# A change to a kernel

A Trainium2 kernel in raw Bass. Each change is traced through the code before it is run; then its result is given, and at the end why.

## The inputs

The reference program's inputs, by name, type and shape:

~~~text
x: float32 [8, 512, 512]
ctx_512: float32 [8, 64, 128]
L0_xattn_Wq: float32 [512, 512]
L0_xattn_Wkv_expand: float32 [1024, 128]
L0_xattn_Wout: float32 [512, 512]
L0_ffn_router_w: float32 [8, 512]
L0_ffn_wg: float32 [8, 512, 256]
L0_ffn_wu: float32 [8, 512, 256]
L0_ffn_wd: float32 [8, 256, 512]
L0_ffn_sg_w: float32 [512, 256]
L0_ffn_sg_b: float32 [256]
L0_ffn_su_w: float32 [512, 256]
L0_ffn_su_b: float32 [256]
L0_ffn_sd_w: float32 [256, 512]
L0_ffn_sd_b: float32 [512]
~~~

## The kernel

This version passes the check below. Parts that the changes do not touch are left out, as marked.

~~~python
import concourse.bass as bass
from concourse import mybir
from contextlib import ExitStack
F32 = mybir.dt.float32
F16 = mybir.dt.float16
I32 = mybir.dt.int32
U32 = mybir.dt.uint32
ALU = mybir.AluOpType
ACT = mybir.ActivationFunctionType
AX = mybir.AxisListType
P = 128
B, S, H = 8, 512, 512
NH, HD = 16, 32
SK, L = 64, 128
E, I = 8, 256
C = H // P
CI = I // P
PAIRS = NH // 2
# ... lines 19 to 22 left out
SLOTS = 2 * T + E - 1
VW = HD + 1
# ... lines 25 to 28 left out
ROUTE_AT = 10
# ... lines 30 to 37 left out
GU = C * 2 * I
WE = GU + CI * H
PIECE = 512
PIECES = WE // PIECE
W_UP = 2.0 ** 14
X_UP = 2.0 ** 11
P_UP = 2.0 ** 14
# ... lines 45 to 53 stand in the diff
    xn_dram = nc.dram_tensor("normed_tokens", [TOKENS, ROW], F32, kind="Internal").ap()
    xT_dram = nc.dram_tensor("normed_turned", [TOKENS, 2 * H], F16, kind="Internal").ap()
    mag_dram = nc.dram_tensor("magnitudes", [E * P * 3], F32, kind="Internal").ap()
    stack = ExitStack()
    with stack:
        def sb(name, shape, dt=F32):
            return stack.enter_context(nc.sbuf_tensor(name, shape, dt))
        def sem(name):
            return stack.enter_context(nc.semaphore(name))
# ... lines 63 to 66 left out
        at = 0
# ... lines 68 to 71 left out
        ctx_sb, wk_sb, wv_sb, wq_raw, wo_raw, sh_raw, r_raw = staged
        ctx_sb = ctx_sb.rearrange("p (b d k) -> p b d k", b=B, d=2)
        w_sh = sb("w_sh", [P, 2, WE], F16)
        w_q = sb("w_q", [P, 2, C * H], F16)
        w_o = sb("w_o", [P, 2, C * H], F16)
        w_r = sb("w_r", [P, 2, C * E], F16)
        sizes = (C * B * SK, B * PAIRS * HD, C * HPC * SK, PAIRS * 2 * VW)
        kv_store = sb("kv_store", [P, sum(sizes)])[:, :]
        k_all, v_all, k_bd, v_bd = [kv_store[:, sum(sizes[:n]):sum(sizes[:n + 1])].bitcast(F16) for n in range(4)]
        k_all = k_all.rearrange("p (v c k) -> p v c k", v=2, c=C)
        v_all = v_all.rearrange("p (v b r d) -> p v b r d", v=2, b=B, r=PAIRS)
# ... lines 83 to 87 left out
        sd_bias = sb("sd_bias", [P, H])
        ident16 = sb("ident16", [P, P], mybir.dt.bfloat16)
        too_late = sb("too_late", [P, SK], mybir.dt.bfloat16)
# ... lines 91 to 98 stand in the diff
        sc = sb("sc", [P, N_SC])
        emag = sb("emag", [P, 3])
        emax = sb("emax", [P, 3])
        epow = sb("epow", [P, E, 2])
# ... lines 103 to 105 left out
        xn1 = sb("xn1", [P, H])
        xn1T = sb("xn1T", [P, 2, C, P], F16)
# ... lines 108 to 123 left out
        mag_rows = sb("mag_rows", [P, P * 3])
# ... lines 125 to 143 left out
        QUADS = T // 4
# ... lines 145 to 167 left out
        GATE_BANK, UP_BANK, DOWN_BANK, XG_BANK, RANK_BANK, HOT_BANK = (5, 7), (2, 3), (0, 1), (4, 6), 4, 6
# ... lines 169 to 173 left out
        psum = stack.enter_context(nc.psum_tensor("psum", [P, 8, 512], F32))
        def bank(n, k=1):
            return psum[:, n:n + k, :].rearrange("p n w -> p (n w)")
        def flat(t4):
            return t4.rearrange("p c q -> p (c q)")
        waits_met = sem("waits_met")
        ctx_in, wq_in, wo_in, wsh_in, bias_in = [sem(n) for n in ("ctx_in", "wq_in", "wo_in", "wsh_in", "bias_in")]
        const_made, const_ready, kv_zeroed = sem("const_made"), sem("const_ready"), sem("kv_zeroed")
        mags_ready, mags_turned, diag_ready, mags_spread, scale_chain, scales_ready = [sem(n) for n in (
            "mags_ready", "mags_turned", "diag_ready", "mags_spread", "scale_chain", "scales_ready")]
        wq_hi, wq_split, wo_split, wsh_split = [sem(n) for n in ("wq_hi", "wq_split", "wo_split", "wsh_split")]
        k_mm, k_hi, k_split, v_mm, v_hi, v_split, k_bd_ready, v_bd_ready = [sem(n) for n in (
            "k_mm", "k_hi", "k_split", "v_mm", "v_hi", "v_split", "k_bd_ready", "v_bd_ready")]
        expert_in, e_mags, e_mags_stored, e_mags_back, e_chain, e_scales_ready, piece_hi, piece_split = [
            sem(n) for n in ("expert_in", "e_mags", "e_mags_stored", "e_mags_back", "e_chain", "e_scales_ready",
                             "piece_hi", "piece_split")]
# ... lines 190 to 196 left out
        xn1_ready, xn1T_mm, xn1T_hi, xn1T_ready, q_mm, qT_hi, qT_ready = [sem(n) for n in (
# ... lines 198 to 221 left out
        wo_scaled, wsh_scaled = sem("wo_scaled"), sem("wsh_scaled")
# ... lines 223 to 225 left out
        def live(tile):
            return not isinstance(tile, int) or 0 <= tile < T
        def wait(eng, semaphore, value):
            if not isinstance(value, int) or value > 0:
                eng.wait_ge(semaphore, value)
# ... lines 231 to 240 stand in the diff
                step(tile // TPB, tile % TPB)
                if tile > T:
# ... lines 243 to 253 left out
        def ranked(n):
            return n - T if T <= n < ENTRIES else None
# ... lines 256 to 271 stand in the diff
        def _(sp):
            def load_x(tile, j):
                wait(sp, xn1_ready, tile - 1)
                sp.dma_start(x_in[:, j % 2, 0:H], x[bass.ds(tile * P, P), :]).then_inc(xa_loaded[j % 2], 16)
            def load_again(tile, j):
                wait(sp, x1_ready, tile - 1)
                sp.dma_start(x_in[:, 2 + j % 2, 0:H], x[bass.ds(tile * P, P), :]).then_inc(xr_loaded[j % 2], 16)
# ... lines 279 to 290 stand in the diff
                if live(tile + 1) and not (isinstance(b, int) and (b, j) == (0, 0)):
                    load_x(tile + 1, j + 1)
                if live(t3):
                    load_again(t3, j + 1)
# ... lines 295 to 309 stand in the diff
                    sp.dma_start(xn_dram[bass.ds(t5 * P, P), 0:H], xn2[:, (j + 1) % 2, 0:H]
                                 ).then_inc(xn2_stored[(j + 1) % 2], 16)
                if live(t6):
                    sp.wait_ge(logits_ready, t6 + 1)
                    sp.dma_start(xn_dram[bass.ds(t6 * P, P), H:ROW],
                                 logits[:, bass.ds(t6, 1), :].rearrange("p o e -> p (o e)")).then_inc(logits_stored, 16)
                if live(t5):
# ... lines 317 to 324 stand in the diff
                else:
                    sp.wait_ge((q_mm, scores_mm, av_mm, av_mm)[n], T)
# ... lines 327 to 346 left out
            for d in range(2):
                sp.dma_start(ctx_sb[:, :, d, :], ctxT).then_inc(ctx_in, 16)
            sp.dma_start(wv_sb, wvT).then_inc(ctx_in, 16)
# ... lines 350 to 360 stand in the diff
            with sp.Fori(3, B - 1) as b:
                for j in range(TPB):
# ... lines 363 to 396 left out
        def _(pool):
# ... lines 398 to 414 left out
            def inv_std(which, tile):
# ... lines 416 to 420 left out
                pool.tensor_tensor(rstd[:, which, 1:2], rstd[:, which, 0:1], minus_half[:, :],
                                   ALU.pow).then_inc(ln_pow[which], 1)
                pool.wait_ge(ln_pow[which], tile + 1)
                plain(pool)
                pool.tensor_scalar(rstd[:, which, 2:3], moments[:, which, 0:1], -1.0, rstd[:, which, 1:2],
                                   ALU.mult, ALU.mult).then_inc(ln_rstd[which], 1)
            def low_piece(e, k):
                pool.wait_ge(piece_hi, 2 * (e * PIECES + k + 1))
                plain(pool)
                pool.tensor_tensor(split_piece(e, 1, k), piece[:, :], split_piece(e, 0, k),
                                   ALU.subtract).then_inc(piece_split, 1)
            def low_weights(dst, scaled, start, size, done):
# ... lines 433 to 447 stand in the diff
                    rows = slice(HD * h, HD * h + HD)
                    plain(pool)
                    pool.tensor_copy(k_bd[rows, :, :, h, :], k_all[rows, :, :, bass.ds(b * SK, SK)]).then_inc(k_bd_ready, 1)
                    pool.wait_ge(k_bd_ready, HPC * b + h + 1)
            def batch_values(b):
                for h in range(2):
                    rows = slice(SK * h, SK * h + SK)
# ... lines 455 to 459 left out
            def step(b, j):
                tile = TPB * b + j
                t2, t3, t4, t5 = [tile - n for n in range(2, 6)]
# ... lines 463 to 472 stand in the diff
                    pool.wait_ge(xn2T_hi, 2 * (t5 + 1))
                    if j == 3:
                        wait(pool, v_bd_ready, 2 * (b + 1) if live(t3) else 0)
# ... lines 476 to 480 left out
                if j == 1 and live(t2 + 1):
                    wait(pool, scores_mm, t2 + 1)
# ... lines 483 to 485 left out
                    if live(t5):
                        pool.wait_ge(xn2T_ready, t5 + 1)
                    batch_keys(b)
                if live(t4):
                    inv_std(1, t4)
                    pool.wait_ge(x1_ready, t4 + 1)
                    wait(pool, base_stored, 16 * t4)
                    if isinstance(t4, int) and t4 == 0:
                        pool.wait_ge(bias_in, 32)
# ... lines 495 to 506 stand in the diff
                step(tile // TPB, tile % TPB)
            pool.wait_ge(av_mm, T)
            pool.wait_ge(xn1T_mm, T)
# ... lines 510 to 519 left out
            iota(steps128.rearrange("p (e t) -> p e t", **te), [[0, E], [P, T]], 0, 0)
            iota(iota_p16, [[1, P]], 0, 0)
            iota(iota_s, [[1, SLOTS]], 0, 0)
            iota(iota_s16, [[1, SLOTS]], 0, 0)
# ... lines 524 to 529 stand in the diff
            pool.wait_ge(logits_stored, 16 * T)
            def gather(t):
                wait(pool, y_w_ready, t - 3)
# ... lines 533 to 535 left out
            def add(t):
                pool.wait_ge(y_ready, T + t + 1)
                wait(pool, y_added[t % 2], 16 * (t // 2))
# ... lines 539 to 554 left out
                pool.wait_ge(y_added[i], 16 * ((SLOTS + 1 - i) // 2))
        @block.scalar
# ... lines 557 to 584 stand in the diff
                act.wait_ge(e_scales_ready, e + 1)
                wait(act, piece_split, e * PIECES + k)
                plain(act)
                copy(split_piece(e, 0, k), raw_piece(e, k), esc_now, piece_hi)
                copy(piece[:, :], raw_piece(e, k), esc_now, piece_hi)
            def step(b, j):
                tile = TPB * b + j
                t1, t2, t3, t4, t5, t6 = [tile - n for n in range(1, 7)]
# ... lines 593 to 599 left out
                if live(t5):
                    act.wait_ge(ln_rstd[1], t5 + 1)
                    wait(act, xn2_stored[(j + 1) % 2], 16 * (TPB // 2 * b + (j - 5) // 2))
                    act.activation(xn2[:, (j + 1) % 2, 0:H], x1, ACT.Identity, bias=rstd[:, 1, 2:3],
                                   scale=rstd[:, 1, 1:2]).then_inc(xn2_ready, 1)
                if live(t4):
                    act.wait_ge(attnT_mm, t4 + 1)
                    copy(flat(attnT[:, 0, :, :]), bank(4), 1.0, attnT_hi)
                if live(t3):
# ... lines 609 to 617 stand in the diff
                    copy(flat(xn2T[:, 0, :, :]), bank(6), X_UP, xn2T_hi)
# ... lines 619 to 632 stand in the diff
                if live(t2):
                    act.wait_ge(shifted, t2 + 1)
                    act.activation(probs[:, :, :], probs[:, :, :], ACT.Exp, scale=sc[:, S_EXP:S_EXP + 1]).then_inc(probs_ready, 1)
# ... lines 636 to 641 stand in the diff
                for i in range(4):
                    tok = 4 * quad + i
                    copy(hot_hi[quad % 2][:, :, i, :], hot_hi[quad % 2][:, :, i, :], token_no[:, tok:tok + 1], hot_hi_ready)
            def entry(n):
# ... lines 646 to 655 left out
                if elive(m):
                    wait(act, hid_ready, m)
                    if tm is None:
                        act.wait_ge(gate_mm, m + 1)
                        for o in range(CI):
                            ins = act.activation(silu_g[:, o * P:(o + 1) * P], psum[:, GATE_BANK[m % 2], o * P:(o + 1) * P],
                                                 ACT.Silu, bias=sh_bias[:, o:o + 1], scale=sc[:, S_GU:S_GU + 1])
                        ins.then_inc(silu_ready, 1)
                        act.wait_ge(hid_ready, m + 1)
                        wait(act, down_mm, m - 1)
# ... lines 666 to 671 stand in the diff
                        act.wait_ge(up_mm, m + 1)
                        act.activation(silu_g[:, :], psum[:, GU_BANK[m % 2], 0:I], ACT.Silu, scale=gate_scale_at[:, tm:tm + 1]
# ... lines 674 to 676 left out
        def _(dve):
            links = [0]
            def link(ins):
                links[0] += 1
                ins.then_inc(scale_chain, 1)
# ... lines 682 to 688 stand in the diff
                dve.tensor_scalar(mag_diag[0:n, group - 1, 0:n], ident[0:n, 0:n], mag_max[0:n, group - 1:group], None,
                                  ALU.mult).then_inc(diag_ready, 1)
                dve.wait_ge(mags_spread, group)
                link(dve.tensor_scalar(maxima[:, a:z], psum[:, 6, P:P + n], TINY, None, ALU.max))
                link(dve.tensor_scalar(pow2[:, a:z].bitcast(I32), maxima[:, a:z].bitcast(I32), 0x7F800000, None,
                                       ALU.bitwise_and))
                link(dve.tensor_scalar(inv2[:, a:z].bitcast(I32), pow2[:, a:z].bitcast(I32), -1.0, float(0x7F000000),
                                       ALU.mult, ALU.add))
            def col(table, n):
                return table[:, n:n + 1]
            def low(dst, src, scale, high, done):
                dve.scalar_tensor_tensor(dst, src, scale, high, ALU.mult, ALU.subtract).then_inc(done, 1)
            def first_weights():
                dve.wait_ge(ctx_in, 64)
                magnitude(M_CTX, staged[0])
                magnitude(M_WK, wk_sb)
# ... lines 705 to 743 stand in the diff
                g, inv_g = col(sc, S_BASE), col(sc, S_HID)
                link(dve.tensor_scalar(g.bitcast(I32), col(sc, S_TMP2).bitcast(I32), 0x7F800000, None, ALU.bitwise_and))
                link(dve.tensor_scalar(inv_g.bitcast(I32), g.bitcast(I32), -1.0, float(0x7F000000), ALU.mult, ALU.add))
                link(dve.tensor_scalar(inv_g, inv_g, inv_g, 2.0 ** 13, ALU.mult, ALU.mult))
                link(dve.tensor_scalar(inv_g, inv_g, col(sc, S_GU), None, ALU.mult))
                link(dve.tensor_scalar(sh_bias[:, CI:2 * CI], sh_bias[:, CI:2 * CI], col(inv2, M_GU), X_UP * W_UP,
# ... lines 750 to 756 stand in the diff
            def join_stats(which, tile):
                dve.wait_ge(ln_chain[which], tile + 1)
                plain(dve)
                dve.bn_aggr(moments[:, which, :], stats[:, which, :]).then_inc(ln_var[which], 1)
            def expert_magnitudes(e, n):
                if n == 0:
                    dve.wait_ge(expert_in, 16 * (e + 1))
                    wait(dve, e_mags_stored, 16 * e)
                start, size = ((0, GU // 2), (GU // 2, GU // 2), (GU, WE - GU))[n]
# ... lines 766 to 768 left out
            def expert_scales(e, n):
# ... lines 770 to 788 left out
                if n == 5:
                    dve.tensor_scalar(esc[:, bass.ds(e, 1), :].rearrange("p o n -> p (o n)"), i2, W_UP, None, ALU.mult
                                      ).then_inc(e_scales_ready, 1)
# ... lines 792 to 799 stand in the diff
                if live(tile):
                    join_stats(0, tile)
# ... lines 802 to 808 stand in the diff
                if live(t4):
                    dve.wait_ge(attnT_hi, t4 + 1)
                    dve.tensor_tensor(flat(attnT[:, 1, :, :]), bank(4), flat(attnT[:, 0, :, :]),
# ... lines 812 to 814 left out
                if live(t3):
                    for n in range(2):
                        dve.wait_ge(probsT_hi, 2 * t3 + n + 1)
                        low(probsT_flat[:, 8 * P + 4 * P * n:8 * P + 4 * P * n + 4 * P], bank(n), P_UP,
# ... lines 819 to 827 stand in the diff
                if live(t2):
                    dve.wait_ge(scores_mm, t2 + 1)
                    wait(dve, probsT_mm, 2 * t2)
                    scores = bank(2, 2).rearrange("p (h k) -> p h k", k=SK)
                    dve.tensor_reduce(head_max[:, :], scores, AX.X, ALU.max).then_inc(max_ready, 1)
                if scaled is not None:
                    expert_scales(scaled, 4)
                if live(t2):
# ... lines 836 to 841 stand in the diff
                    wait(dve, x1b_ready, t4)
                    wait(dve, xn2_ready, t4)
                    dve.scalar_tensor_tensor(x1, bank(4), col(sc, S_X1), x_in[:, 2 + j % 2, 0:H], ALU.mult,
# ... lines 845 to 849 left out
                if live(t3):
                    dve.wait_ge(av_mm, t3 + 1)
                    av = psum[:, 0:2, 0:4 * 2 * VW].rearrange("p n (q w) -> p n q w", w=VW)
                    dve.reciprocal(recip[:, :].rearrange("p (n q) -> p n q", n=2), av[:, :, :, HD]).then_inc(recip_ready, 1)
                if live(t4):
                    join_stats(1, t4)
                if live(t3):
                    dve.wait_ge(recip_ready, t3 + 1)
                    wait(dve, attnT_mm, t3)
                    dve.tensor_tensor(attn[:, :, :].rearrange("p (n q) d -> p n q d", n=2), av[:, :, :, 0:HD],
                                      recip[:, :].rearrange("p (n q) -> p n q", n=2)[:, :, :, None].to_broadcast(
                                          [P, 2, NH // 2, HD]), ALU.mult).then_inc(attn_ready, 1)
# ... lines 862 to 868 stand in the diff
                ins.then_inc(route_chain, 1)
                dve.wait_ge(route_chain, route_links[0])
# ... lines 871 to 880 left out
            within, first, lo, hi = [picked[:, n, :, :] for n in (1, 2, 3, 4)]
# ... lines 882 to 1001 left out
            def entry(n):
# ... lines 1003 to 1021 left out
                if elive(m):
                    dve.wait_ge(silu_ready, m + 1)
                    dve.wait_ge(up_mm, m + 1)
                    if tm is None:
                        wait(dve, hidT_ready, m)
                        up = psum[:, UP_BANK[m % 2], 0:I]
                        for o in range(CI):
                            here = slice(o * P, (o + 1) * P)
                            ins = dve.scalar_tensor_tensor(hid[:, here], up[:, here], sh_bias[:, CI + o:CI + o + 1],
# ... lines 1031 to 1059 left out
        def _(pe):
            def transposes(dst, src, n, done):
                for c in range(n):
                    last = pe.transpose(dst[:, c * P:(c + 1) * P], src[:, c * P:(c + 1) * P], ident[:, :])
                last.then_inc(done, 1)
            PASSES = ((0, 0), (0, 1), (1, 0))
            def product(dst, lhsT, rhs, n, done=None):
                for c in range(n):
                    for a, z in PASSES:
                        last = pe.matmul(dst, lhsT(a, c), rhs(z, c), start=(c == 0 and a == z == 0),
                                         stop=(c == n - 1 and a == 1))
                if done is not None:
                    last.then_inc(done, 1)
            def chunks(t4):
# ... lines 1074 to 1103 stand in the diff
                    for c in range(C):
                        for a, z in PASSES:
                            last = pe.matmul(dst[:, o * P:(o + 1) * P], weights(a, c, o), xT[:, z, c, :],
                                             start=(c == 0 and a == z == 0), stop=(c == C - 1 and a == 1))
                last.then_inc(done, 1)
            def step(b, j):
                tile = TPB * b + j
                t1, t2, t3, t4, t5, t6 = [tile - n for n in range(1, 7)]
                if live(t2):
# ... lines 1113 to 1119 stand in the diff
                    if isinstance(t6, int) and t6 == 0:
# ... lines 1121 to 1127 stand in the diff
                    transposes(bank(4), attn_flat, C, attnT_mm)
                if live(t3):
                    pe.wait_ge(probs_ready, t3 + 1)
# ... lines 1131 to 1143 stand in the diff
                    pe.wait_ge(qT_ready, t2 + 1)
                    if isinstance(t2, int) and t2 == 0:
                        pe.wait_ge(v_split, 4)
                    wait(pe, shifted, t2)
                    if j == 2:
                        pe.wait_ge(k_bd_ready, HPC * (b + 1))
                    for c in range(C):
                        dst = psum[:, 2 + c // 2, (c % 2) * 2 * P:(c % 2) * 2 * P + 2 * P]
                        for a, z in PASSES:
                            last = pe.matmul(dst, qT[:, a, c, :], k_bd[:, z, c, :, :].rearrange("p h k -> p (h k)"),
                                             start=(a == z == 0 and (j != 2 or c % 2 == 0)), stop=(a == 1 and j != 2))
                        if j == 2 and c % 2 == 1:
                            last = pe.matmul(bank(2 + c // 2).rearrange("p (h k) -> p h k", k=SK), ident16[:, :],
# ... lines 1157 to 1163 left out
                if live(t3):
                    pe.wait_ge(probsT_ready, 2 * (t3 + 1))
                    if j == 3:
                        pe.wait_ge(v_bd_ready, 2 * (b + 1))
                    for r in range(PAIRS):
                        dst = psum[:, r // 4, (r % 4) * 2 * VW:(r % 4 + 1) * 2 * VW]
                        for a, z in PASSES:
                            last = pe.matmul(dst, probsT[:, a, r, :], v_bd[:, z, r, :, :].rearrange("p h w -> p (h w)"),
# ... lines 1172 to 1177 stand in the diff
                pe.wait_ge(route_const, 3)
                pe.wait_ge(x1_ready, T)
                pe.matmul(psum[:, RANK_BANK, 0:TE], tri, both, start=True, stop=True)
                pe.matmul(psum[:, RANK_BANK, TE:2 * TE], ones_pp, both, start=True, stop=True).then_inc(rank_mm, 1)
            def hot(quad):
                half, n = quad // (QUADS // 2), quad % 2
                pe.wait_ge(hot_ready, quad + 1)
                pe.wait_ge(hot_hi_ready, 4 * (quad + 1))
                for k in range(2):
                    for i in range(4):
                        last = pe.matmul(psum[:, HOT_BANK, half * SLOTS:(half + 1) * SLOTS], hot_lo[:, n, k, i, :],
# ... lines 1189 to 1276 left out
~~~

## The check

Each version is built for the chip and then run in the instruction-level simulator with its race detector on. The run must end, and the outputs must be finite and agree with the reference within bounds. A version can fail by a data race, a semaphore race, a deadlock, NaN or inf, wrong values, a read of memory that it has not written, or a refusal by the build. The simulator fills memory that was never written with NaN and refuses most reads of bytes that still belong to an earlier tile.

## Change 1, to the kernel above

~~~diff
--- before.py
+++ after.py
@@ -45,9 +45,11 @@
 KV_UP = 2.0 ** 6
 Q_DOWN = 2.0 ** -20
 XW = 1.0 / (X_UP * W_UP)
-M_CTX, M_WK, M_WV, M_WQ, M_WO, M_GU, M_DOWN, M_BIAS, M_R = range(9)
+M_CTX, M_WK, M_WV, M_WQ, M_WO, M_R, M_GU, M_DOWN, M_BIAS = range(9)
 N_MAG = 9
-MAGS = N_MAG - M_WO
+GROUPS = ((M_CTX, M_WO), (M_WO, M_GU), (M_GU, N_MAG))
+MAGS = M_WO
+VALUE_PAIRS = ((0, 4), (3, 2), (1, 0), (2, 4))
 (S_K, S_V, S_EXP, S_X1, S_GU, S_HID, S_BASE, S_R, S_TMP, S_TMP2) = range(10)
 N_SC = 10
 def xattn_moe(nc, x, ctxT, wqT, wkT, wvT, woT, routerT, experts, shared, sh_b, sd_b, out):
@@ -91,8 +93,8 @@
         minus_half = sb("minus_half", [P, 1])
         mags = sb("mags", [P, N_MAG])
         maxima = sb("maxima", [P, N_MAG])
-        mag_max = sb("mag_max", [MAGS, 2])
-        mag_diag = sb("mag_diag", [MAGS, 2, MAGS])
+        mag_max = sb("mag_max", [MAGS, 3])
+        mag_diag = sb("mag_diag", [MAGS, 3, MAGS])
         ones_rows = sb("ones_rows", [MAGS, P])
         pow2 = sb("pow2", [P, N_MAG])
         inv2 = sb("inv2", [P, N_MAG])
@@ -231,10 +233,10 @@
         def plain(eng):
             eng.sem_inc(waits_met, 1)
         def over_tiles(eng, step, entry):
-            for b in range(2):
+            for b in range(3):
                 for j in range(TPB):
                     step(b, j)
-            with eng.Fori(2, B) as b:
+            with eng.Fori(3, B) as b:
                 for j in range(TPB):
                     step(b, j)
             for tile in range(T, T + LAG):
@@ -256,16 +258,19 @@
         def found(e):
             return None if isinstance(e, int) and not 0 <= e < E else e
         def pieces_at(b, j):
-            e = found(b - 2 if j == 0 else b - 1)
+            e = found(b - 3 if j == 0 else b - 2)
             return (None, ()) if e is None or j == 1 else (e, ((4, 5), None, (0, 1), (2, 3))[j])
         def raw_piece(e, k):
             return exp_raw[:, bass.ds(e * WE + k * PIECE, PIECE)]
         def split_piece(e, v, k):
             return w_exp[:, bass.ds(e, 1), v, k * PIECE:(k + 1) * PIECE].rearrange("p o w -> p (o w)")
-        def value_parts(v, b, h):
+        def value_banks(n):
+            first = VALUE_PAIRS[n][1]
+            return (first, first + 2) if first == 4 else (first, first + 1)
+        def value_parts(v, n, h):
             rows = slice(SK * h, SK * h + SK)
-            at = (4 + b) % 8
-            return v_all[rows, v, b:b + 4, :, :], psum[rows, at:at + 4, :].rearrange(
+            b, (a, z) = 2 * VALUE_PAIRS[n][0], value_banks(n)
+            return v_all[rows, v, b:b + 2, :, :], psum[rows, a:z + 1:z - a, :].rearrange(
                 "p b (r h d) -> p b r h d", h=2, d=HD)[:, :, :, h, :]
         block = stack.enter_context(nc.Block())
         @block.sync
@@ -279,12 +284,14 @@
             def load_expert(e):
                 sp.dma_start(exp_raw[:, bass.ds(e * WE, WE)],
                              experts[:, bass.ds(e, 1), :].rearrange("p o w -> p (o w)")).then_inc(expert_in, 16)
-            def through_dram(e):
-                here = mag_dram[bass.ds(e * P * 3, P * 3)]
+            def to_dram(e):
                 sp.wait_ge(e_mags, 3 * (e + 1))
-                sp.dma_start(here.rearrange("(p n) -> p n", n=3), emag[:, :]).then_inc(e_mags_stored, 16)
+                sp.dma_start(mag_dram[bass.ds(e * P * 3, P * 3)].rearrange("(p n) -> p n", n=3), emag[:, :]
+                             ).then_inc(e_mags_stored, 16)
+            def from_dram(e):
                 sp.wait_ge(e_mags_stored, 16 * (e + 1))
-                sp.dma_start(mag_rows[:, :], here.partition_broadcast(P)).then_inc(e_mags_back, 16)
+                sp.dma_start(mag_rows[:, :], mag_dram[bass.ds(e * P * 3, P * 3)].partition_broadcast(P)
+                             ).then_inc(e_mags_back, 16)
             def step(b, j):
                 tile = TPB * b + j
                 t3, t5, t6 = tile - 3, tile - 5, tile - 6
@@ -295,15 +302,17 @@
                 if live(t5):
                     sp.wait_ge(x1b_ready, t5 + 1)
                     sp.dma_start(out[bass.ds(t5 * P, P), :], base).then_inc(base_stored, 16)
-                e = found(b + 1)
-                if j == 0 and isinstance(b, int) and b == 2:
+                e = found(b)
+                if j == 0 and found(b - 2) is not None:
+                    from_dram(b - 2)
+                if j == 2 and isinstance(b, int) and b == 2:
                     sp.wait_ge(wsh_split, 7)
                     sp.wait_ge(wo_split, 4)
-                    sp.wait_ge(wq_split, 1)
+                    sp.wait_ge(wq_split, 2)
                     sp.wait_ge(k_split, 1)
-                    sp.wait_ge(v_split, 4)
-                if j == 0 and e is not None:
-                    sp.wait_ge(expert_in, 16 * e)
+                    sp.wait_ge(v_split, 8)
+                if j == 2 and e is not None:
+                    wait(sp, expert_in, 16 * e)
                     load_expert(e)
                 if live(t5):
                     sp.wait_ge(xn2_ready, t5 + 1)
@@ -317,8 +326,8 @@
                     sp.wait_ge(xn2T_ready, t5 + 1)
                     sp.dma_start(xT_dram[bass.ds(t5 * P, P), :], xn2T[:, :, :, :].rearrange("p v c q -> p (v c q)")
                                  ).then_inc(xT_stored, 16)
-                if j == 3 and found(b) is not None:
-                    through_dram(b)
+                if j == 3 and found(b - 1) is not None:
+                    to_dram(b - 1)
             def load_shared(n):
                 if n >= 4:
                     sp.wait_ge(up_mm, n - 3)
@@ -350,11 +359,10 @@
             sp.dma_start(wq_raw, wqT).then_inc(wq_in, 16)
             load_x(1, 1)
             sp.dma_start(wo_raw, woT).then_inc(wo_in, 16)
-            sp.dma_start(r_raw, routerT).then_inc(wsh_in, 16)
+            sp.dma_start(r_raw, routerT).then_inc(wo_in, 16)
             sp.dma_start(sh_raw, shared).then_inc(wsh_in, 16)
             sp.dma_start(sh_bias[:, :], sh_b).then_inc(bias_in, 16)
             sp.dma_start(sd_bias[:, :], sd_b.partition_broadcast(P)).then_inc(bias_in, 16)
-            load_expert(0)
             for b in range(3):
                 for j in range(TPB):
                     step(b, j)
@@ -433,15 +441,15 @@
                 pool.tensor_tensor(dst[:, 1, start:start + size], scaled[:, start:start + size],
                                    dst[:, 0, start:start + size], ALU.subtract).then_inc(done, 1)
             def more_weights(tile):
-                if tile in (2, 3):
-                    pool.wait_ge(wo_scaled, 2)
-                    for k in range(2 * tile - 4, 2 * tile - 2):
+                if tile == 4:
+                    for k in range(4):
+                        pool.wait_ge(wo_scaled, 2 * (k + 1))
                         low_weights(w_o, wo_raw, k * PIECE, PIECE, wo_split)
-                if tile == 4:
-                    pool.wait_ge(wsh_scaled, 6)
+                    pool.wait_ge(wsh_scaled, 2)
                     low_weights(w_r, r_raw, 0, C * E, wsh_split)
                 if tile in (5, 6, 7):
                     for k in range(2 * tile - 10, 2 * tile - 8):
+                        pool.wait_ge(wsh_scaled, 2 * (k + 2))
                         low_weights(w_sh, sh_raw, k * PIECE, PIECE, wsh_split)
             def batch_keys(b):
                 for h in range(HPC):
@@ -463,10 +471,12 @@
                 e, pieces = pieces_at(b, j)
                 if live(tile):
                     inv_std(0, tile)
+                if isinstance(tile, int):
+                    more_weights(tile)
                 if j == 3 and live(t3):
                     wait(pool, av_mm, t3)
-                    if isinstance(t3, int) and t3 == 0:
-                        pool.wait_ge(v_split, 4)
+                    if isinstance(t3, int):
+                        pool.wait_ge(v_split, 2 if t3 == 0 else 8)
                     pool.wait_ge(ln_rstd[0], tile + 1)
                     batch_values(b)
                 if live(t5):
@@ -495,12 +505,10 @@
                     pool.tensor_tensor(base, x1, sd_bias[:, :], ALU.add).then_inc(x1b_ready, 1)
                 if len(pieces) > 1:
                     low_piece(e, pieces[1])
-                if isinstance(tile, int):
-                    more_weights(tile)
-            for b in range(2):
+            for b in range(3):
                 for j in range(TPB):
                     step(b, j)
-            with pool.Fori(2, B) as b:
+            with pool.Fori(3, B) as b:
                 for j in range(TPB):
                     step(b, j)
             for tile in range(T, T + LAG):
@@ -524,6 +532,8 @@
             iota(iota_e, [[1, E]], 0, 0)
             iota(token_no.rearrange("p (h t) -> p h t", h=2), [[0, 2], [P, T // 2]], 1, 1)
             iota(adds_before_f[:, 0, :], [[16, (SLOTS - 1) // 2], [0, 2]], 0, 0)
+            for k in range(PIECES):
+                low_piece(E - 1, k)
             pool.wait_ge(gather_ready, 1)
             for i in range(2):
                 pool.wait_ge(xn2_stored[i], 16 * T // 2)
@@ -557,28 +567,35 @@
         def _(act):
             def copy(dst, src, scale, done):
                 act.activation(dst, src, ACT.Copy, scale=scale).then_inc(done, 1)
+            def high_values(n):
+                act.wait_ge(v_mm, n + 1)
+                for h in range(2):
+                    copy(*value_parts(0, n, h), sc[SK * h:SK * h + SK, S_V:S_V + 1], v_hi)
             def first_weights():
                 act.wait_ge(scales_ready, 1)
+                for half in range(2):
+                    here = slice(half * C * H // 2, (half + 1) * C * H // 2)
+                    copy(w_q[:, 0, here], wq_raw[:, here], sc[:, S_TMP:S_TMP + 1], wq_hi)
                 act.wait_ge(k_mm, 1)
                 copy(k_all[:, 0, :, :].rearrange("p c k -> p (c k)"), bank(0, 4), sc[:, S_K:S_K + 1], k_hi)
-                copy(w_q[:, 0, :], wq_raw, sc[:, S_TMP:S_TMP + 1], wq_hi)
-                for b in (0, 4):
-                    act.wait_ge(v_mm, b + 4)
-                    for h in range(2):
-                        copy(*value_parts(0, b, h), sc[SK * h:SK * h + SK, S_V:S_V + 1], v_hi)
-            def more_weights():
-                act.wait_ge(wo_in, 16)
-                act.wait_ge(wsh_in, 32)
-                act.wait_ge(scales_ready, 2)
-                copy(w_o[:, 0, :], wo_raw, inv2[:, M_WO:M_WO + 1], wo_scaled)
-                copy(wo_raw, wo_raw, inv2[:, M_WO:M_WO + 1], wo_scaled)
-            def shared_weights():
-                copy(w_r[:, 0, :], r_raw, inv2[:, M_R:M_R + 1], wsh_scaled)
-                copy(r_raw, r_raw, inv2[:, M_R:M_R + 1], wsh_scaled)
-                copy(w_sh[:, 0, 0:GU], sh_raw[:, 0:GU], inv2[:, M_GU:M_GU + 1], wsh_scaled)
-                copy(sh_raw[:, 0:GU], sh_raw[:, 0:GU], inv2[:, M_GU:M_GU + 1], wsh_scaled)
-                copy(w_sh[:, 0, GU:WE], sh_raw[:, GU:WE], inv2[:, M_DOWN:M_DOWN + 1], wsh_scaled)
-                copy(sh_raw[:, GU:WE], sh_raw[:, GU:WE], inv2[:, M_DOWN:M_DOWN + 1], wsh_scaled)
+                high_values(0)
+            def weight_piece(dst, raw, start, size, which, done):
+                here = slice(start, start + size)
+                copy(dst[:, 0, here], raw[:, here], inv2[:, which:which + 1], done)
+                copy(raw[:, here], raw[:, here], inv2[:, which:which + 1], done)
+            def more_weights(tile):
+                if tile == 3:
+                    act.wait_ge(scales_ready, 2)
+                    for k in range(4):
+                        weight_piece(w_o, wo_raw, k * PIECE, PIECE, M_WO, wo_scaled)
+                    weight_piece(w_r, r_raw, 0, C * E, M_R, wsh_scaled)
+                if tile in (4, 5, 6):
+                    act.wait_ge(scales_ready, 3)
+                    for k in (2 * tile - 8, 2 * tile - 7):
+                        weight_piece(w_sh, sh_raw, k * PIECE, PIECE, M_GU if k < GU // PIECE else M_DOWN, wsh_scaled)
+            def turn_first(tile):
+                act.wait_ge(xn1T_mm, tile + 1)
+                copy(flat(xn1T[:, 0, :, :]), bank(7), X_UP, xn1T_hi)
             def high_piece(e, k):
                 which = 0 if k < GU // PIECE else 1
                 esc_now = esc[:, bass.ds(e, 1), which]
@@ -609,9 +626,10 @@
                     for n in range(2):
                         act.wait_ge(probsT_mm, 2 * t3 + n + 1)
                         copy(probsT_flat[:, 4 * P * n:4 * P * n + 4 * P], bank(n), P_UP, probsT_hi)
-                if live(t1):
-                    act.wait_ge(xn1T_mm, t1 + 1)
-                    copy(flat(xn1T[:, 0, :, :]), bank(7), X_UP, xn1T_hi)
+                if isinstance(t2, int) and t2 == 0:
+                    high_values(1)
+                if live(t1) and not (isinstance(t1, int) and t1 == 0):
+                    turn_first(t1)
                 if live(t5):
                     act.wait_ge(xn2T_mm, t5 + 1)
                     wait(act, xT_stored, 16 * t5)
@@ -619,14 +637,15 @@
                 if live(t5):
                     wait(act, xn2T_ready, t5)
                     copy(xn2T_f[:, :], bank(6), X_UP, xn2T_hi)
-                if isinstance(b, int) and (b, j) == (0, 2):
-                    more_weights()
-                if isinstance(b, int) and (b, j) == (0, 3):
-                    shared_weights()
                 if live(tile):
                     act.wait_ge(ln_rstd[0], tile + 1)
                     act.activation(xn1[:, :], x_in[:, j % 2, 0:H], ACT.Identity, bias=rstd[:, 0, 2:3],
                                    scale=rstd[:, 0, 1:2]).then_inc(xn1_ready, 1)
+                if isinstance(t2, int) and t2 == 0:
+                    high_values(2)
+                    high_values(3)
+                if isinstance(tile, int):
+                    more_weights(tile)
                 if pieces:
                     high_piece(e, pieces[0])
                 entry_amid(tile, entry)
@@ -636,6 +655,7 @@
                 if len(pieces) > 1:
                     high_piece(e, pieces[1])
                 if isinstance(b, int) and (b, j) == (0, 0):
+                    turn_first(0)
                     first_weights()
             def hot_tokens(quad):
                 act.wait_ge(hot_at_ready, quad + 1)
@@ -666,6 +686,8 @@
                         copy(flat(hidT[:, m % 2, 0, :, :]), hid[:, :], sc[:, S_HID:S_HID + 1], hidT_hi)
                         if HOT_AT <= n < HOT_AT + QUADS:
                             hot_tokens(n - HOT_AT)
+                        if ROUTE_AT <= n < ROUTE_AT + PIECES:
+                            high_piece(E - 1, n - ROUTE_AT)
                     else:
                         if tm == 0:
                             act.wait_ge(tables_ready, 1)
@@ -682,7 +704,8 @@
                 dve.wait_ge(scale_chain, links[0])
             def magnitude(col, src):
                 dve.tensor_reduce(mags[:, col:col + 1], src, AX.X, ALU.max, apply_absolute_value=True).then_inc(mags_ready, 1)
-            def powers(a, z, group):
+            def powers(group):
+                a, z = GROUPS[group - 1]
                 n = z - a
                 dve.wait_ge(mags_turned, group)
                 link(dve.tensor_reduce(mag_max[0:n, group - 1:group], psum[0:n, 6, 0:P], AX.X, ALU.max))
@@ -705,39 +728,49 @@
                 magnitude(M_WV, wv_sb)
                 dve.wait_ge(wq_in, 16)
                 magnitude(M_WQ, wq_raw)
-                powers(0, M_WO, 1)
+                turn_first(0)
+                powers(1)
                 link(dve.tensor_scalar(col(sc, S_TMP), col(inv2, M_WQ), W_UP, None, ALU.mult))
                 link(dve.tensor_scalar(col(sc, S_K), col(inv2, M_WK), col(inv2, M_CTX), KV_UP, ALU.mult, ALU.mult))
                 link(dve.tensor_scalar(col(sc, S_V), col(inv2, M_WV), col(inv2, M_CTX), KV_UP, ALU.mult, ALU.mult))
                 link(dve.tensor_scalar(col(sc, S_EXP), col(pow2, M_WK), col(pow2, M_CTX), SCALE * XW / (Q_DOWN * KV_UP),
                                        ALU.mult, ALU.mult))
                 dve.tensor_scalar(col(sc, S_EXP), col(sc, S_EXP), col(pow2, M_WQ), None, ALU.mult).then_inc(scales_ready, 1)
+            def low_values(n):
+                for h in range(2):
+                    dve.wait_ge(v_hi, 2 * n + h + 1)
+                    dst, src = value_parts(1, n, h)
+                    low(dst, src, sc[SK * h:SK * h + SK, S_V:S_V + 1], value_parts(0, n, h)[0], v_split)
+            def first_splits():
+                for half in range(2):
+                    here = slice(half * C * H // 2, (half + 1) * C * H // 2)
+                    dve.wait_ge(wq_hi, half + 1)
+                    low(w_q[:, 1, here], wq_raw[:, here], col(sc, S_TMP), w_q[:, 0, here], wq_split)
                 dve.wait_ge(k_hi, 1)
                 low(k_all[:, 1, :, :].rearrange("p c k -> p (c k)"), bank(0, 4), col(sc, S_K),
                     k_all[:, 0, :, :].rearrange("p c k -> p (c k)"), k_split)
-                for n, b in enumerate((0, 4)):
-                    for h in range(2):
-                        dve.wait_ge(v_hi, 2 * n + h + 1)
-                        dst, src = value_parts(1, b, h)
-                        low(dst, src, sc[SK * h:SK * h + SK, S_V:S_V + 1], value_parts(0, b, h)[0], v_split)
-                    if n == 0:
-                        dve.wait_ge(wq_hi, 1)
-                        low(w_q[:, 1, :], wq_raw, col(sc, S_TMP), w_q[:, 0, :], wq_split)
-            def more_scales():
-                dve.wait_ge(wo_in, 16)
+                low_values(0)
+            def turn_first(tile):
+                dve.wait_ge(xn1T_hi, tile + 1)
+                low(flat(xn1T[:, 1, :, :]), bank(7), X_UP, flat(xn1T[:, 0, :, :]), xn1T_ready)
+            def second_scales():
+                dve.wait_ge(wo_in, 32)
                 magnitude(M_WO, wo_raw)
-                dve.wait_ge(wsh_in, 32)
+                magnitude(M_R, r_raw)
+                powers(2)
+                link(dve.tensor_scalar(col(sc, S_X1), col(pow2, M_WV), col(pow2, M_CTX), 1.0 / (KV_UP * W_UP),
+                                       ALU.mult, ALU.mult))
+                link(dve.tensor_scalar(col(sc, S_X1), col(sc, S_X1), col(pow2, M_WO), None, ALU.mult))
+                link(dve.tensor_scalar(col(sc, S_R), col(pow2, M_R), XW, None, ALU.mult))
+                dve.tensor_scalar(inv2[:, M_WO:M_GU], inv2[:, M_WO:M_GU], W_UP, None, ALU.mult).then_inc(scales_ready, 1)
+            def third_scales():
+                dve.wait_ge(wsh_in, 16)
                 magnitude(M_GU, sh_raw[:, 0:GU])
                 magnitude(M_DOWN, sh_raw[:, GU:WE])
                 dve.wait_ge(bias_in, 32)
                 magnitude(M_BIAS, sh_bias[:, :])
-                magnitude(M_R, r_raw)
-                powers(M_WO, N_MAG, 2)
-                link(dve.tensor_scalar(col(sc, S_X1), col(pow2, M_WV), col(pow2, M_CTX), 1.0 / (KV_UP * W_UP),
-                                       ALU.mult, ALU.mult))
-                link(dve.tensor_scalar(col(sc, S_X1), col(sc, S_X1), col(pow2, M_WO), None, ALU.mult))
+                powers(3)
                 link(dve.tensor_scalar(col(sc, S_GU), col(pow2, M_GU), XW, None, ALU.mult))
-                link(dve.tensor_scalar(col(sc, S_R), col(pow2, M_R), XW, None, ALU.mult))
                 link(dve.tensor_scalar(col(sc, S_TMP2), col(pow2, M_BIAS), 2.0, None, ALU.mult))
                 link(dve.scalar_tensor_tensor(col(sc, S_TMP2), col(pow2, M_GU), 2.0 ** 10, col(sc, S_TMP2),
                                               ALU.mult, ALU.add))
@@ -750,7 +783,7 @@
                                        ALU.mult, ALU.mult))
                 link(dve.tensor_scalar(g, g, g, 2.0 ** -13 / W_UP, ALU.mult, ALU.mult))
                 link(dve.tensor_scalar(g, g, col(pow2, M_DOWN), None, ALU.mult))
-                dve.tensor_scalar(inv2[:, M_WO:N_MAG], inv2[:, M_WO:N_MAG], W_UP, None, ALU.mult).then_inc(scales_ready, 1)
+                dve.tensor_scalar(inv2[:, M_GU:N_MAG], inv2[:, M_GU:N_MAG], W_UP, None, ALU.mult).then_inc(scales_ready, 1)
             def stage_stats(which, src, tile):
                 wait(dve, ln_rstd[which], tile)
                 dve.bn_stats(stats[:, which, :], src).then_inc(ln_chain[which], 1)
@@ -792,8 +825,8 @@
             def step(b, j):
                 tile = TPB * b + j
                 t1, t2, t3, t4 = [tile - n for n in range(1, 5)]
-                e = found(b)
-                scaled = found(b - 1) if j == 1 else None
+                e = found(b - 1)
+                scaled = found(b - 2) if j == 1 else None
                 if live(tile):
                     dve.wait_ge(xa_loaded[j % 2], 16 * (TPB // 2 * b + j // 2 + 1))
                     stage_stats(0, x_in[:, j % 2, 0:H], tile)
@@ -802,7 +835,9 @@
                 if live(t2):
                     dve.wait_ge(qT_hi, t2 + 1)
                     low(flat(qT[:, 1, :, :]), bank(5), Q_DOWN, flat(qT[:, 0, :, :]), qT_ready)
-                if e is not None and j in ((1, 2, 3) if isinstance(b, int) and b == 0 else (0, 2, 3)):
+                if isinstance(t2, int) and t2 == 0:
+                    low_values(1)
+                if e is not None and j != 1:
                     expert_magnitudes(e, max(0, j - 1))
                 if scaled is not None:
                     expert_scales(scaled, 0)
@@ -819,9 +854,8 @@
                             probsT_flat[:, 4 * P * n:4 * P * n + 4 * P], probsT_ready)
                 if scaled is not None:
                     expert_scales(scaled, 2)
-                if live(t1):
-                    dve.wait_ge(xn1T_hi, t1 + 1)
-                    low(flat(xn1T[:, 1, :, :]), bank(7), X_UP, flat(xn1T[:, 0, :, :]), xn1T_ready)
+                if live(t1) and not (isinstance(t1, int) and t1 == 0):
+                    turn_first(t1)
                 if scaled is not None:
                     expert_scales(scaled, 3)
                 entry_amid(tile, entry)
@@ -836,6 +870,9 @@
                     dve.wait_ge(max_ready, t2 + 1)
                     dve.tensor_tensor(probs[:, :, :], scores, head_max[:, :, None].to_broadcast([P, NH, SK]),
                                       ALU.subtract).then_inc(shifted, 1)
+                if isinstance(t2, int) and t2 == 0:
+                    low_values(2)
+                    low_values(3)
                 if live(t4):
                     dve.wait_ge(proj_mm, t4 + 1)
                     dve.wait_ge(xr_loaded[j % 2], 16 * (TPB // 2 * b + j // 2 - 1))
@@ -862,7 +899,11 @@
                 if isinstance(b, int) and (b, j) == (0, 0):
                     first_weights()
                 if isinstance(b, int) and (b, j) == (0, 1):
-                    more_scales()
+                    first_splits()
+                if isinstance(b, int) and (b, j) == (0, 2):
+                    second_scales()
+                if isinstance(b, int) and (b, j) == (0, 3):
+                    third_scales()
             route_links = [0]
             def then(ins):
                 route_links[0] += 1
@@ -1074,30 +1115,38 @@
                 return lambda v, c: t4[:, v, c, :]
             def columns(w, width, first=0):
                 return lambda v, c: w[:, v, first + c * width:first + (c + 1) * width]
-            def spread_magnitudes(a, z):
+            def spread_magnitudes(group):
+                a, z = GROUPS[group - 1]
                 n = z - a
                 pe.wait_ge(mags_ready, z)
                 pe.transpose(psum[0:n, 6, 0:P], mags[:, a:z], ident[:, :]).then_inc(mags_turned, 1)
-                pe.wait_ge(diag_ready, 1 if a == 0 else 2)
-                pe.matmul(psum[:, 6, P:P + n], ones_rows[0:n, :], mag_diag[0:n, 0 if a == 0 else 1, 0:n],
+                pe.wait_ge(diag_ready, group)
+                pe.matmul(psum[:, 6, P:P + n], ones_rows[0:n, :], mag_diag[0:n, group - 1, 0:n],
                           start=True, stop=True).then_inc(mags_spread, 1)
-            def values(b):
-                pe.matmul(bank((4 + b) % 8), ctx_sb[:, b, :, :].rearrange("p d k -> p (d k)"), wv_sb,
-                          start=True, stop=True).then_inc(v_mm, 1)
+            def values(n):
+                for i in range(2):
+                    last = pe.matmul(bank(value_banks(n)[i]), ctx_sb[:, 2 * VALUE_PAIRS[n][0] + i, :, :].rearrange(
+                        "p d k -> p (d k)"), wv_sb, start=True, stop=True)
+                last.then_inc(v_mm, 1)
             def first_products():
                 pe.wait_ge(ctx_in, 4 * 16)
                 for c in range(C):
                     last = pe.matmul(psum[:, c, :].rearrange("p (b k) -> p b k", b=B), wk_sb[:, c * P:(c + 1) * P],
                                      ctx_sb[:, :, 0, :], start=True, stop=True)
                 last.then_inc(k_mm, 1)
-                spread_magnitudes(0, M_WO)
+                spread_magnitudes(1)
                 pe.wait_ge(scales_ready, 1)
-                for b in range(4):
-                    values(b)
+                values(0)
+            def more_values():
                 pe.wait_ge(k_split, 1)
-                for b in range(4, B):
-                    values(b)
+                values(1)
+                values(2)
                 pe.wait_ge(v_split, 2)
+                values(3)
+            def turn_first(tile):
+                pe.wait_ge(xn1_ready, tile + 1)
+                wait(pe, xn1T_ready, tile)
+                transposes(bank(7), xn1[:, :], C, xn1T_mm)
             pe.wait_ge(const_ready, 4)
             def turned(dst, xT, weights, n, done):
                 for o in range(n):
@@ -1113,7 +1162,7 @@
                     pe.wait_ge(xn1T_ready, t2 + 1)
                     wait(pe, qT_ready, t2)
                     if isinstance(t2, int) and t2 == 0:
-                        pe.wait_ge(wq_split, 1)
+                        pe.wait_ge(wq_split, 2)
                     turned(bank(5), xn1T, lambda v, c, o: w_q[:, v, c * H + o * P:c * H + (o + 1) * P], C, q_mm)
                 if live(t6):
                     pe.wait_ge(xn2T_ready, t6 + 1)
@@ -1121,7 +1170,13 @@
                         pe.wait_ge(wsh_split, 1)
                     product(psum[:, 6, 0:E], chunks(xn2T), columns(w_r, E), C, router_mm)
                 if isinstance(b, int) and (b, j) == (0, 2):
-                    spread_magnitudes(M_WO, N_MAG)
+                    more_values()
+                if isinstance(b, int) and (b, j) == (0, 3):
+                    pe.wait_ge(v_split, 8)
+                    spread_magnitudes(2)
+                if isinstance(b, int) and (b, j) == (1, 0):
+                    pe.wait_ge(scales_ready, 2)
+                    spread_magnitudes(3)
                 if live(t4):
                     pe.wait_ge(attn_ready, t4 + 1)
                     wait(pe, x1_ready, t4)
@@ -1131,13 +1186,13 @@
                     wait(pe, attn_ready, t3)
                     for n in range(2):
                         transposes(bank(n), probs_flat[:, 4 * P * n:4 * P * n + 4 * P], PAIRS // 2, probsT_mm)
-                if live(t1):
-                    pe.wait_ge(xn1_ready, t1 + 1)
-                    wait(pe, xn1T_ready, t1)
-                    transposes(bank(7), xn1[:, :], C, xn1T_mm)
+                if live(t1) and not (isinstance(t1, int) and t1 == 0):
+                    turn_first(t1)
                 if live(t5):
                     pe.wait_ge(xn2_ready, t5 + 1)
                     wait(pe, logits_ready, t5)
+                    if isinstance(t5, int) and t5 == 0:
+                        pe.wait_ge(scales_ready, 3)
                     transposes(bank(6), xn2[:, (j + 1) % 2, :], C, xn2T_mm)
                 entry_amid(tile, entry)
                 if live(t2):
@@ -1172,6 +1227,7 @@
                                              start=(a == z == 0), stop=(a == 1))
                     last.then_inc(av_mm, 1)
                 if isinstance(b, int) and (b, j) == (0, 0):
+                    turn_first(0)
                     first_products()
             def rank():
                 pe.wait_ge(both_ready, 1)
~~~

### Trace

1. Hunks in order.
- Columns renumbered: WO=4, R=5, GU=6, DOWN=7, BIAS=8; GROUPS of 4, 2, 3 columns; MAGS 5 to 4; VALUE_PAIRS added.
- `mag_max`, `mag_diag` get three groups.
- `over_tiles`: 3 static batches, then Fori from 3.
- `pieces_at` one batch later; `value_parts` takes pair n, banks (4,6), (2,3), (0,1), (4,6).
- SP: `through_dram` split into `to_dram` (b-1, j=3) and `from_dram` (b-2, j=0); expert b loads at j=2; r_raw moves to `wo_in`.
- Pool: `more_weights` earlier in the step, new counts; `low_piece(E-1, k)` after the iotas.
- ACT: `first_weights` shortened, `weight_piece`, `turn_first`, `high_values`; expert 7's pieces in entries 10 to 15.
- DVE: `first_splits`, `second_scales`, `third_scales`, `low_values`, `turn_first`.
- PE: `spread_magnitudes(group)`, `values(n)`, `more_values`, `turn_first`; new waits on `v_split`, `scales_ready`, `wq_split`.

2. Magnitude groups. DVE writes CTX, WK, WV, WQ (mags_ready 4), then WO, R (6), then GU, DOWN, BIAS (9). PE waits `mags_ready, z` with z = 4, 6, 9. Columns within each call are written before the count reaches z. n is 4, 2, 3, within the 4 rows of `mag_max`, `mag_diag` and `ones_rows`. The `inv2` ranges M_WO:M_GU and M_GU:N_MAG cover what `weight_piece` uses. The counts agree.

3. First step (0,0), is there a cycle? ACT writes xn1(0); PE `turn_first(0)` waits xn1_ready 1 and fills bank 7; ACT `turn_first(0)` reads it; DVE, after four magnitudes, waits xn1T_hi 1 and reads bank 7. PE meanwhile does k products in banks 0 to 3 and waits mags_ready 4, already issued by DVE ahead of its own wait. `powers(1)` follows, then scales_ready 1, which frees ACT's w_q halves and PE's `values(0)`. Each wait is met by an earlier item; no cycle.

4. Is xn1 overwritten early? ACT's xn1(1) at (0,1) follows its own wait `xn1T_mm, tile + 1` = 1 at the end of (0,0), so PE has read xn1(0). Later tiles keep `turn_first(t1)` ahead of the xn1 write.

5. Value banks. `psum[rows, a:z+1:z-a, :]` gives 4:7:2 (banks 4, 6), 2:4:1, 0:2:1. Both sides are [64, 2, 8, 32]; batches start at 0, 6, 2, 4, so all eight are covered.
- Pair 0 in bank 6 follows group 1's reads of bank 6, through scales_ready 1.
- Pairs 1 and 2 take banks 2,3 and 0,1 after `k_split, 1`; k_split follows k_hi, so both readers of K are done.
- Pair 3 retakes 4,6 after `v_split, 2`, and each low follows its high.

6. Do ACT and DVE collide in a value bank? DVE waits `v_hi, 2 * n + h + 1`, so with h=0 it reads partitions 0-63 while ACT may read 64-127. The Trainium skill's PSUM page says different quadrants of one bank may be accessed together. Bank 5 (q_mm) lies between 4 and 6 but is not in the stepped access, so a q product beside pair 0 or 3 touches another bank.

7. Tile 2 by hand.
- PE: q_mm after wq_split 2; values(1), values(2); v_split 2 (from DVE (0,1)); values(3); turn_first(1); scores after v_split 4.
- ACT: qT, high_values(1), turn_first(1), xn1(2), high_values(2) and (3), then Exp.
- DVE: qT low, low_values(1) giving v_split 4, turn_first(1), max and shift of the scores, low_values(2) and (3) giving 8.

Scores in banks 2,3 follow the low of pair 1. ACT's high values depend only on v_mm up to 4, issued before PE's scores. No wait points forward.

8. Tile 3. PE waits `v_split, 8` before `spread_magnitudes(2)` in bank 6, and before probsT into banks 0,1 and, at tile 4, attnT into bank 4. Group 2 needs mags_ready 6 from the end of DVE (0,2), then scales_ready 2. ACT's `more_weights(3)` waits for 2 after probsT_hi and xn1(3); PE has already passed the spread. Pool's `v_split, 2` for batch 0 is right, since pair 0 holds batches 0 and 1; tile 7 waits for 8.

9. Tile 4 and after. PE spreads group 3 after scales_ready 2 and mags_ready 9 (end of DVE (0,3)). ACT waits for 3 only after xn1(4). Bank 6 is next written by xn2 transposes at tile 5, behind `scales_ready, 3`. Pool tile 4 waits wo_scaled 2, 4, 6, 8 and wsh_scaled 2, all from ACT tile 3. Tiles 5, 6, 7 wait 4,6 / 8,10 / 12,14, which ACT makes at tiles 4, 5, 6. `inv_std(0, tile)` comes before those waits, so ACT's xn1 is not held. The router's wsh_split 1 is still w_r, the first in.

10. Input semaphores. wo and r share `wo_in`, waited at 32, the full count for both. sh alone is on `wsh_in`, waited at 16. ACT's removed waits are covered by scales_ready, which follows DVE's waits.

11. Raw region and loads. Experts 0 and 1 load unguarded at (0,2) and (1,2); expert 2 and later sit behind wsh_split 7, wo_split 4, wq_split 2, k_split 1, v_split 8, the final counts. The earlier version loaded 0, 1 and 2 unguarded, so the guard now comes at a lower index. The layout of the staged slices is left out.

12. Expert pipeline. For e: load at b=e j=2, magnitudes at b=e+1 j=0,2,3, `to_dram` at b=e+1 j=3 on e_mags 3(e+1), `from_dram` at b=e+2 j=0, scales at j=1, pieces at j=2, j=3 and the next j=0. emag for e+1 waits e_mags_stored 16(e+1). mag_rows for e+1 is refilled only after e_mags 3(e+2), whose last increment DVE issues after its scales of e. Middle trip b=4: load 4, magnitudes 3, scales 2, pieces 2 (4,5 of 1 at j=0). Static b=2 ends with pieces 0-3 of expert 0; Fori b=3 j=0 takes 4 and 5. Continuous.

13. Last trips. Expert 6's pieces 4,5 fall on tile 36. Expert 7's scales fall on tile 37 (b=9, j=1), its pieces on tile 38 onward, replaced by entries 10 to 15. With t6 the deepest stage the tail must reach tile 37; LAG itself is left out. ACT entry 10+k waits piece_split 42+k; Pool's loop waits piece_hi 2(42+k+1). So each hands to the other in order. Pool reaches the loop after its iotas and before `gather_ready`, so routing constants are made first. Could ACT entry 11 wait on something Pool does later? Besides `high_piece`'s e_scales_ready and piece_split, its printed waits are gate_mm, hid_ready and down_mm; of these only piece_split is Pool's, and it is handed over in order. Whether some late buffer overlays expert 7's raw bytes, and the wait before expert 7's weights are read, are left out.

14. Weighing. No printed line gives a fault. The riskiest new access is pair 3's product into banks 4 and 6, reused at once by the group 2 spread; `pe.wait_ge(v_split, 8)` closes its reuse and `v_split, 2` its start. Residual risk lies in the unseen overlays around expert 7's late pieces and in the tail length. The forecast is a pass.

Verdict before the run: it passes the check (chance of passing: 80 in 100).

### Result

The version was refused by the build.

~~~text
AssertionError: scalar_tensor_tensor: in0 lowers to [[4096, 64], [1024, 2], [64, 8], [1, 32]], which has 3 free dimensions of more than one element; the compiler back end takes at most two besides the partition dimension (contiguous dimensions merge: slice or rearrange the operand so that they do, or issue one scalar_tensor_tensor per outer index) (the compiler back end: "ScalarTensorTensor instruction requires 2D or 3D inputs")
  line 902, in step: first_splits()
  line 752, in first_splits: low_values(0)
  line 743, in low_values: low(dst, src, sc[SK * h:SK * h + SK, S_V:S_V + 1], value_parts(0, n, h)[0], v_split)
  line 723, in low: dve.scalar_tensor_tensor(dst, src, scale, high, ALU.mult, ALU.subtract).then_inc(done, 1)
~~~

## Trying a fix

The message refuses `in0`, the PSUM source of the first `low` in `low_values(0)`. Pair 0 takes banks 4 and 6, so `psum[rows, a:z + 1:z - a, :]` steps 1024 elements between banks. Picking `h` leaves 8 heads at step 64 and 32 elements at step 1. Since 8 * 64 = 512, the heads merge with the bank dimension only for neighbouring banks; step 1024 leaves three free dimensions, and the instruction takes two. The changed `value_parts` and `VALUE_PAIRS` set this off; the earlier `at:at + 4` stepped 512. Pair 3 has the same banks, while pairs 1 and 2 merge. A repair must issue one subtraction per bank and still add 1 to `v_split` per half. Doing so in `low_values` keeps bank 5 free for q products and every wait unchanged.

~~~diff
--- before.py
+++ after.py
@@ -741,5 +741,9 @@
                     dve.wait_ge(v_hi, 2 * n + h + 1)
                     dst, src = value_parts(1, n, h)
-                    low(dst, src, sc[SK * h:SK * h + SK, S_V:S_V + 1], value_parts(0, n, h)[0], v_split)
+                    high = value_parts(0, n, h)[0]
+                    for i in range(2):
+                        ins = dve.scalar_tensor_tensor(dst[:, i, :, :], src[:, i, :, :], sc[SK * h:SK * h + SK, S_V:S_V + 1],
+                                                       high[:, i, :, :], ALU.mult, ALU.subtract)
+                    ins.then_inc(v_split, 1)
             def first_splits():
                 for half in range(2):
~~~

Each source is now 8 heads by 32 elements in one bank, two free dimensions, for all four pairs. The increment sits on the second instruction of each half, and VectorE works in order, so `v_split` still ends at 8 and its waits keep their meaning. The new writes are disjoint. The remaining risk is what the build refusal hid: ScalarE's stepped copy beside bank 5, the left-out overlays around expert 7, and the tail length. A pass is more likely than not. Chance of passing: 72 in 100.

The patched version passed the check.

The run confirms that one-bank operands pass, with `v_split` raised once per half; the patched version was not run on a chip. It cures the fault, and the value pairs, banks and waits of the change stay. The cost is one more instruction per half: 16 subtractions in place of 8, though pairs 1 and 2 could have stayed whole. The try's "must issue one subtraction per bank" is too strict: neighbouring banks for pairs 0 and 3 would also have let the dimensions merge, but their reuse would have had to be traced anew. `high_values` keeps its stepped source for the ScalarE copies, and they passed too.

## Why change 1 failed

The deciding rule comes from the message: the limit on free dimensions is counted after contiguous ones merge, so what matters is whether the bank step equals the span of the dimension inside it. Before the change `psum[rows, at:at + 4, :]` took adjacent banks, and bank and `r` merged into 32 steps of 64, which left two free dimensions.

On a chip. The build refuses this version, so no program exists and nothing reaches a chip.

The trace in hindsight. Step 5 went wrong. It wrote out the slice, "banks 4, 6", gave both sides as "[64, 2, 8, 32]", and, apart from the order in which the banks are reused, checked only that shapes matched and all eight batches were covered. It took equal shapes to mean a legal operand and never formed the steps.

Step 6 even relied on the gap, "Bank 5 (q_mm) lies between 4 and 6", for the absence of a conflict, without asking what the gap does to the access pattern. The limit stands only in the message, but the printed code gave the numbers of the pattern: `[P, 8, 512]` for `psum`, `(r h d)` with `h=2` and `d=HD` of 32, and `first + 2`.

Step 14's "No printed line gives a fault" is false: the printed `value_parts`, `VALUE_PAIRS` and the `scalar_tensor_tensor` in `low` give the refused operand, and the forecast of a pass rested on that sentence. It ranked pair 3's bank reuse as the riskiest access, yet its operand shares the fault of pair 0. The semaphore counts of 2, 4 and 8 for `v_split` stand: the patched version keeps them and passed.

To carry over. When a change alters the steps of an operand, as here from adjacent PSUM banks to strided ones, write out its step and count pairs, merge what is contiguous, and compare the free dimensions left with the instruction's limit, which is two for `scalar_tensor_tensor`.
